# Conditioned transformer block with attention, feed-forward and linear attention passes

A Trainium2 kernel in raw Bass, and a series of changes to it. Each change is traced through the code, then its result is given.

After a setup pass, the kernel runs an attention pass, a feed-forward pass and a linear attention pass over rows kept in SBUF as `m.x_all`, two sequences of 64 tokens to a tile and 64 tiles in all. In each pass every compute engine calls `pipeline` with its own list of (lag, stage) pairs: at step s a stage of lag k handles tile s − k, and the stages of a step are issued in list order. Early and late steps are unrolled with known tile numbers, and the middle ones run in a `Fori` loop. Buffers have one, two or four slots by tile number; counting semaphores order a producer before its consumer, and `reuse` makes a writer wait until the tile that last held its slot is finished with. Many matmuls take bf16 high and low parts and sum the three products of `SPLITS` in fp32 PSUM.

## The inputs

The reference program's inputs, by name, type and shape:

~~~text
x: float32 [128, 64, 256]
cond_1024: float32 [128, 256]
L0_cond_mat_qkv_w: float32 [768, 256]
L0_cond_q_bias: float32 [256]
L0_cond_v_bias: float32 [256]
L0_cond_scale_mul: float32 [1, 16, 1, 1]
L0_cond_proj_w: float32 [256, 256]
L0_cond_proj_b: float32 [256]
L0_cond_ada_w: float32 [1536, 256]
L0_cond_ada_b: float32 [1536]
L0_cond_fc1_w: float32 [1024, 256]
L0_cond_fc1_b: float32 [1024]
L0_cond_fc2_w: float32 [256, 1024]
L0_cond_fc2_b: float32 [256]
L1_cond_norm_g: float32 [256]
L1_cond_norm_b: float32 [256]
L1_cond_Wq: float32 [256, 256]
L1_cond_bq: float32 [256]
L1_cond_Wk: float32 [256, 256]
L1_cond_bk: float32 [256]
L1_cond_Wv: float32 [256, 256]
L1_cond_bv: float32 [256]
L1_cond_emb_W: float32 [256, 512]
L1_cond_emb_b: float32 [512]
L1_cond_sn_g: float32 [256]
L1_cond_sn_b: float32 [256]
L1_cond_out_W: float32 [256, 256]
L1_cond_out_b: float32 [256]
~~~

## The kernel

This version passes the check below. Parts that the changes do not touch are left out, as marked.

~~~python
import itertools
import math
from contextlib import ExitStack
import numpy as np
import concourse.bass as bass
from concourse import mybir
ALU = mybir.AluOpType
ACT = mybir.ActivationFunctionType
F32 = mybir.dt.float32
BF16 = mybir.dt.bfloat16
X_AXIS = mybir.AxisListType.X
P = 128
B, L, C = 128, 64, 256
H = 16
HD = C // H
D_FF = 1024
NC_ = C // P
SEQ = P // L
TILES = B // SEQ
UNROLL = 4
GROUPS = TILES // UNROLL
HPC = P // HD
G_ = HPC // 2
HI, LO = 0, 1
SPLITS = ((HI, HI), (HI, LO), (LO, HI))
CHUNKED = "(c p) n -> p c n"
X_PARTS = (0, 1, 4, GROUPS)
LOG_100 = math.log(100.0)
LN2 = math.log(2.0)
class Tile:
# ... lines 31 to 33 left out
    def slot(self, slots):
        return self.u % slots
# ... lines 36 to 39 left out
    def rows(self, x):
        return x[:, bass.ds(self.j, 1), self.u]
def pipeline(eng, stages, tiles=TILES, unroll=UNROLL, reach=4):
    deepest = max(lag for lag, _ in stages)
    ahead = min(lag for lag, _ in stages)
    first = -(-(deepest + reach) // unroll)
    last = tiles // unroll + ahead // unroll
    def step(j, u, known):
        for lag, stage in stages:
            if known and not 0 <= unroll * j + u - lag < tiles:
                continue
            stage(Tile(j, u - lag, unroll))
    for s in range(unroll * (ahead // unroll), unroll * first):
        step(0, s, True)
    with eng.Fori(first, last) as j:
        for u in range(unroll):
            step(j, u, False)
    for s in range(unroll * last, tiles + deepest):
        step(0, s, True)
_COLUMNS = (("L0_cond_ada_b", 6 * NC_), ("L1_cond_emb_b", 2 * NC_), ("L1_cond_sn_g", NC_), ("L1_cond_sn_b", NC_),
# ... lines 60 to 71 left out
class Shared:
    def __init__(self, nc, ctx):
        def sb(name, shape, dt):
            return ctx.enter_context(nc.sbuf_tensor(name, shape, dt))
# ... lines 76 to 82 left out
        self.gammas = nc.dram_tensor("gammas", [B, 2 * C], F32, kind="Internal").ap()
        self.w_qkv = sb("w_qkv", [P, 2, NC_, 3 * C], BF16)
        self.w_proj = sb("w_proj", [P, NC_, C], F32)
        self.w_fc1 = sb("w_fc1", [P, 2, NC_, D_FF], BF16)
        self.w_fc2 = sb("w_fc2", [P, 2, D_FF // P, C], BF16)
        self.w_qvk3 = sb("w_qvk3", [P, 2, NC_, 3 * C], BF16)
        self.w_out3 = sb("w_out3", [P, NC_, C], F32)
        self.fc_full = sb("fc_full", [P, 2 * D_FF], F32)
        self.x_here = [ctx.enter_context(nc.semaphore(f"x_here{i}")) for i in range(3)]
        self.columns_here = ctx.enter_context(nc.semaphore("columns_here"))
        self.fc2_here = ctx.enter_context(nc.semaphore("fc2_here"))
        self.ff_here = ctx.enter_context(nc.semaphore("ff_here"))
        self.linear_here = ctx.enter_context(nc.semaphore("linear_here"))
# ... lines 96 to 114 left out
    def allocate_placed(self, nc, ctx):
        def sb(name, shape):
            return ctx.enter_context(nc.sbuf_tensor(name, shape, BF16))
# ... lines 118 to 120 left out
def setup(nc, m, x, cond, qkv_w, q_bias, v_bias, scale_mul, proj_w, proj_b, ada_w, ada_b, fc2_b,
          emb_w, out_b, columns):
    with ExitStack() as ctx:
        def sb(name, shape, dt=F32):
            return ctx.enter_context(nc.sbuf_tensor(name, shape, dt))
        def sem(name):
            return ctx.enter_context(nc.semaphore(name))
# ... lines 128 to 146 left out
        ps = [ctx.enter_context(nc.psum_tensor(f"set_ps{i}", [P, 512], F32)) for i in range(6)]
# ... lines 148 to 172 left out
        def load(eng, loads, signal):
            for to, source in loads:
                eng.dma_start(to, source, allow_slow_non_contiguous=True).then_inc(signal, 16)
        @block.sync
        def _(sp):
            load(sp, [(cond_sb[:], cond)], cond_here)
            load(sp, [(w_ada[:], ada_w.rearrange(CHUNKED, p=P))], ada_here)
            load(sp, [(m.x_all[:, X_PARTS[0]:X_PARTS[1]], x_tiles(x)[:, X_PARTS[0]:X_PARTS[1]])], m.x_here[0])
            load(sp, [(qkv_full[:], qkv_w.rearrange(CHUNKED, p=P))], qkv_here)
            load(sp, [(w_emb[:], emb_w.rearrange(CHUNKED, p=P))], emb_here)
            load(sp, [(m.w_proj[:], proj_w.rearrange(CHUNKED, p=P))], attention_here)
            sp.wait_ge(gammas_made, 1)
            sp.dma_start(m.gammas, gamma_rows[:]).then_inc(gammas_stored, 16)
            sp.wait_ge(gammas_stored, 16)
            part = slice(X_PARTS[1], X_PARTS[2])
            load(sp, [(m.x_all[:, part], x_tiles(x)[:, part])], m.x_here[1])
            sp.wait_ge(attention_here, 16 * 2)
        @block.scalar
        def _(act):
            load(act, [(head_scale[:], scale_mul.rearrange("a h b c -> (a b c) h").to_broadcast([P, H]))], heads_here)
            load(act, [(m.columns[:], columns)], m.columns_here)
            load(act, [(b_ada_row[:], row(ada_b[0:2 * C]))], ada_here)
            act.wait_ge(cond_here, 16)
            act.activation(cond_act[:], cond_sb[:], ACT.Silu).then_inc(silu_done, 1)
            load(act, [(bias_full[:, i * C:(i + 1) * C], row(b)) for i, b in enumerate((v_bias, proj_b, out_b))],
                 biases_here)
            load(act, [(m.b_qk[:, 0:C], row(q_bias))], attention_here)
            load(act, [(m.b_fc2[:], row(fc2_b))], m.ff_here)
            act.wait_ge(heads_made, 1)
            act.activation(head_exp[:], head_scale[:], ACT.Exp).then_inc(exp_done, 1)
            act.wait_ge(consts_made, 8)
            act.activation(m.norm_weight[:, 0:H], head_scale[:], ACT.Exp, scale=-2.0)
            act.wait_ge(qkv_here, 16)
            act.activation(m.w_qkv[:, HI], qkv_full[:], ACT.Copy).then_inc(qkv_hi_made, 1)
        @block.gpsimd
        def _(pool):
            pool.memset(m.ident[:], 0.0).then_inc(consts_made, 1)
            pool.memset(m.minus_half[:], -0.5).then_inc(consts_made, 1)
            pool.memset(m.b_qk[:, C:2 * C], 0.0).then_inc(consts_made, 1)
            pool.memset(m.log_256[:], 8 * LN2).then_inc(consts_made, 1)
            pool.memset(m.norm_weight[:], 1.0).then_inc(consts_made, 1)
            pool.memset(m.eps_norm3[:], 1e-5).then_inc(consts_made, 1)
            pool.memset(m.eps_ln[:], 1e-6).then_inc(consts_made, 1)
            pool.memset(m.same_head[:], 1.0).then_inc(consts_made, 1)
            pool.wait_ge(consts_made, 8)
            pool.affine_select(out=m.ident[:], in_=m.ident[:], compare_op=ALU.not_equal, fill=1.0, base=0,
                               pattern=[[-1, P]], channel_multiplier=1).then_inc(consts_made, 1)
            pool.affine_select(out=band[:].rearrange("p (h e) -> p h e", e=HD),
                               in_=m.same_head[:].rearrange("p (h e) -> p h e", e=HD), compare_op=ALU.is_ge, fill=0.0,
                               base=0, pattern=[[-HD, HPC], [0, HD]], channel_multiplier=1).then_inc(consts_made, 1)
            pool.wait_ge(consts_made, 10)
            pool.affine_select(out=m.same_head[:].rearrange("p (h e) -> p h e", e=HD),
                               in_=band[:].rearrange("p (h e) -> p h e", e=HD), compare_op=ALU.is_ge, fill=0.0,
                               base=HD - 1, pattern=[[HD, HPC], [0, HD]], channel_multiplier=-1).then_inc(consts_made, 1)
            pool.wait_ge(consts_made, 11)
            pool.memset(m.ones[:], 1.0).then_inc(rows_cleared, 1)
            pool.memset(m.bias_rows[:], 0.0).then_inc(rows_cleared, 1)
            pool.memset(m.v_pairs[:], 0.0)
            pool.memset(m.v_split[:, :, :, LO, :, 2 * HD:], 0.0)
            pool.memset(m.v_split[:, :, :, HI, :, 2 * HD:], 1.0)
            pool.wait_ge(rows_cleared, 2)
            pool.wait_ge(qkv_hi_made, 1)
            pool.tensor_tensor(m.w_qkv[:, LO], qkv_full[:], m.w_qkv[:, HI], ALU.subtract)
            pool.wait_ge(biases_split, 1)
            pool.tensor_copy(m.bias_rows[0:1, 0:3 * C], bias_high[0:1]).then_inc(rows_made, 1)
            pool.wait_ge(biases_split, 3)
            pool.wait_ge(rows_made, 1)
            pool.tensor_copy(m.bias_rows[32:33, 0:3 * C], bias_mid[32:33]).then_inc(rows_made, 1)
            pool.wait_ge(rows_made, 2)
        @block.tensor
        def _(pe):
            pe.wait_ge(consts_made, 9)
            pe.wait_ge(silu_done, 1)
            for c in range(NC_):
                last = pe.transpose(ps[0][:, c * P:(c + 1) * P], cond_act[:, c * P:(c + 1) * P], m.ident[:])
            last.then_inc(transposed, 1)
            pe.wait_ge(cond_t_made, 1)
            pe.wait_ge(ada_here, 16 * 2)
            for c in range(NC_):
                last = pe.matmul(ps[1][:, :], cond_t[:, c, :], w_ada[:, c, 0:2 * C], start=(c == 0), stop=(c == NC_ - 1))
            last.then_inc(products, 1)
            for k in range(8):
                for c in range(NC_):
                    last = pe.matmul(ps[2 + k // 4][:, (k % 4) * B:(k % 4 + 1) * B],
                                     w_ada[:, c, 2 * C + k * P:2 * C + (k + 1) * P], cond_t[:, c, :],
                                     start=(c == 0), stop=(c == NC_ - 1))
            last.then_inc(products, 1)
            pe.wait_ge(emb_here, 16)
            for k in range(4):
                for c in range(NC_):
                    last = pe.matmul(ps[4][:, k * B:(k + 1) * B], w_emb[:, c, k * P:(k + 1) * P], cond_t[:, c, :],
                                     start=(c == 0), stop=(c == NC_ - 1))
            last.then_inc(products, 1)
# ... lines 266 to 311 left out
def x_tiles(x):
    return x.rearrange("(j u s) l c -> (s l) j u c", s=SEQ, u=UNROLL)
def reuse(eng, sem, tile, slots, each=1):
    count = tile.since(slots, each)
    if count is not None:
        eng.wait_ge(sem, count)
# ... lines 318 to 324 left out
def attention_pass(nc, m, x, fc1_w, fc2_w):
    PAIRS = H // 2
    QUADS = PAIRS // 2
    VW = 2 * HD + 1
    FC1_AT, FC1_SPLIT, FC2_AT, FC2_SPLIT = 3, 7, 10, 14
    FIRST_OF_PART = [UNROLL * g for g in X_PARTS[:3]]
    with ExitStack() as ctx:
        def sb(name, shape, dt=F32, slots=2):
            return [ctx.enter_context(nc.sbuf_tensor(f"{name}{i}", shape, dt)) for i in range(slots)]
        def sem(name):
            return ctx.enter_context(nc.semaphore(name))
# ... lines 336 to 356 left out
        ps_x = ctx.enter_context(nc.psum_tensor("ps_x", [P, 512], F32))
        ps_qk = ctx.enter_context(nc.psum_tensor("ps_qk", [P, 512], F32))
        ps_v = ctx.enter_context(nc.psum_tensor("ps_v", [P, 512], F32))
        ps_qkt = ctx.enter_context(nc.psum_tensor("ps_qkt", [P, 512], F32))
        ps_s = ctx.enter_context(nc.psum_tensor("ps_s", [P, SEQ, PAIRS, L], F32))
        ps_o = ctx.enter_context(nc.psum_tensor("ps_o", [P, SEQ, 512], F32))
# ... lines 363 to 568 left out
        def _(pe):
# ... lines 570 to 613 left out
            def turn_qk(t):
# ... lines 615 to 619 left out
                last.then_inc(qk_turned, 1)
            def qkv(t):
                a = t.slot(2)
                pe.wait_ge(x1_lo_made, t.n + 1)
# ... lines 624 to 636 left out
                last.then_inc(qkv_done, 1)
            def turn_x(t):
                a = t.slot(2)
                pe.wait_ge(x_hat_made, t.n + 1)
# ... lines 641 to 647 left out
        def _(dve):
            def reduce_norms(t):
                a = t.slot(2)
                dve.wait_ge(squared, t.n + 1)
                reuse(dve, logs_made, t, 2)
                dve.tensor_reduce(norms[a][:], heads(squares[:]), X_AXIS, ALU.add).then_inc(norms_made, 1)
                dve.wait_ge(norms_made, t.n + 1)
                dve.scalar_tensor_tensor(norms[a][:], norms[a][:], 1e-24, m.norm_weight[:], ALU.max, ALU.mult
                                         ).then_inc(norms_weighted, 1)
            def modulate(t):
                a = t.slot(2)
                dve.wait_ge(x_hat_t, t.n + 1)
# ... lines 660 to 664 left out
                last.then_inc(x1_made, 1)
            def residual(t):
                a = t.slot(2)
                dve.wait_ge(proj_done, t.n + 1)
# ... lines 669 to 671 left out
            def v_low(t):
                a = t.slot(2)
                dve.wait_ge(v_hi_made, t.n + 1)
                reuse_v_split(dve, t)
                dve.tensor_tensor(v_of(t, LO), by_quad(ps_vv), v_of(t, HI), ALU.subtract).then_inc(v_lo_made, 1)
            def outputs(t):
                a = t.slot(2)
# ... lines 679 to 704 left out
            def qk_lo(t):
                a = t.slot(2)
                dve.wait_ge(qk_hi_made, t.n + 1)
                dve.tensor_tensor(qk_t[:, :, t.slot(4), LO].rearrange("p w c k -> p w (c k)"),
                                  ps_qkt[:, :].rearrange("p (w k) -> p w k", w=2),
                                  qk_t[:, :, t.slot(4), HI].rearrange("p w c k -> p w (c k)"), ALU.subtract).then_inc(qk_lo_made, 1)
            def hat(t):
                a = t.slot(2)
                dve.wait_ge(rstd_made, t.n + 1)
                reuse(dve, x_hat_t, t, 2)
                dve.tensor_scalar(x_hat[a][:, None, :], t.rows(m.x_all), mean_var[t.slot(4)][:, 0:1], rstd[t.slot(4)][:],
                                  ALU.subtract, ALU.mult).then_inc(x_hat_made, 1)
            def biases(t):
                a = t.slot(2)
                dve.wait_ge(qk_done, t.n + 1)
                reuse(dve, qk_hat_made, t, 2)
                dve.tensor_tensor(qk[a][:], ps_qk[:, :], m.b_qk[:], ALU.add).then_inc(qk_biased, 1)
            pipeline(dve, [(4, biases), (2, modulate), (4, v_low), (10, outputs), (4, reduce_norms),
                           (11, residual), (1, hat), (5, qk_lo), (-1, statistics), (0, aggregate)])
# ... lines 724 to 732 left out
def feed_forward_pass(nc, m, wq, wk, wv, bq, bk, bv, out_w):
    T = UNROLL
    BLOCKS = TILES // T
    F_CHUNKS = D_FF // P
    N = T * P
    with ExitStack() as ctx:
        def sb(name, shape, dt=F32, slots=2):
            return [ctx.enter_context(nc.sbuf_tensor(f"f_{name}{i}", shape, dt)) for i in range(slots)]
        def sem(name):
            return ctx.enter_context(nc.semaphore(f"f_{name}"))
        qvk3_full = m.fc_full[:, 0:NC_ * 3 * C].rearrange("p (c n) -> p c n", c=NC_)
        biases3 = sb("biases3", [P, 3 * C], F32, 1)[0]
        biases3_high, biases3_mid = m.w_qkv[:, HI, 0, :], m.w_qkv[:, HI, 1, :]
        b_norm3_wide = m.fc_full[:, 6 * C:6 * C + NC_ * P].rearrange("p (c n) -> p c n", c=NC_)
        minus_g_norm3 = sb("minus_g_norm3", [P, NC_], F32, 1)[0]
        stats = sb("stats", [P, T, 6])
        mean_var = sb("mean_var", [P, T, 2])
        rstd = sb("rstd", [P, T])
        x_hat = sb("x_hat", [P, T, C])
        x2 = sb("x2", [P, NC_, N], F32, 1)[0]
# ... lines 753 to 756 left out
        branch = sb("branch", [P, T, C])
        ps_t = ctx.enter_context(nc.psum_tensor("f_ps_t", [P, NC_, N], F32))
        ps_h = [ctx.enter_context(nc.psum_tensor(f"f_ps_h{i}", [P, N], F32)) for i in range(4)]
        ps_y = ctx.enter_context(nc.psum_tensor("f_ps_y", [P, T, C], F32))
        gain_here = [sem(f"gain_here{i}") for i in range(2)]
        qvk3_here = sem("qvk3_here")
        qvk3_hi_made = sem("qvk3_hi_made")
        norm3_widened = sem("norm3_widened")
        norm3_carried = sem("norm3_carried")
        biases3_summed = sem("biases3_summed")
        biases3_split = sem("biases3_split")
        stats_made = sem("stats_made")
        mean_made = sem("mean_made")
# ... lines 770 to 791 left out
        def by_block(a, t):
            a = a[:].rearrange("p c (b s) -> p c b s", s=T * SEQ)[:, :, bass.ds(t.n, 1), :]
            return a.rearrange("p c b s -> p c (b s)")[:, :, :, None].to_broadcast([P, NC_, T * SEQ, L])
        def run(eng, stages):
            pipeline(eng, stages, BLOCKS, 2, 2)
        @block.sync
        def _(sp):
            sp.dma_start(m.w_out3[:], out_w.rearrange(CHUNKED, p=P)).then_inc(m.linear_here, 16)
            for k, source in enumerate((wq, wv, wk)):
                sp.dma_start(qvk3_full[:, :, k * C:(k + 1) * C], source.rearrange(CHUNKED, p=P)).then_inc(qvk3_here, 16)
            for k, source in enumerate((bq, bv, bk)):
                sp.dma_start(biases3[:, k * C:(k + 1) * C], source[None, :].to_broadcast([P, C])).then_inc(qvk3_here, 16)
            sp.wait_ge(m.linear_here, 16)
        @block.gpsimd
        def _(pool):
            def shift(t):
                pool.wait_ge(x_scaled, t.n + 1)
                pool.tensor_tensor(x2[:].rearrange("p c (s l) -> p c s l", l=L),
                                   x2[:].rearrange("p c (s l) -> p c s l", l=L), by_block(m.shift2, t), ALU.add
                                   ).then_inc(x2_made, 1)
            def rstd_of(t):
                a = t.slot(2)
                reuse(pool, x_hat_made, t, 2, T)
                pool.wait_ge(mean_made, (t.n + 1) * T)
                pool.tensor_tensor(rstd[a][:], mean_var[a][:, :, 1], m.eps_ln[:].to_broadcast([P, T]), ALU.add
                                   ).then_inc(var_eps_made, 1)
                pool.wait_ge(var_eps_made, t.n + 1)
                pool.tensor_tensor(rstd[a][:], rstd[a][:], m.minus_half[:], ALU.pow).then_inc(rstd_made, 1)
            def update(t):
                if isinstance(t.n, int) and t.n == BLOCKS - 1:
                    return
                a = t.slot(2)
                pool.wait_ge(branch_made, t.n + 1)
                pool.wait_ge(gain_here[a], (t.j + 1) * 16 * SEQ)
                pool.tensor_tensor(branch[a][:], branch[a][:], gain[a][:], ALU.mult).then_inc(branch_gained, 1)
            def add(t):
                if isinstance(t.n, int) and t.n == BLOCKS - 1:
                    return
                a = t.slot(2)
                pool.wait_ge(branch_gained, t.n + 1)
                pool.tensor_tensor(rows(t), rows(t), branch[a][:], ALU.add).then_inc(x_updated, 1)
            def h_low_odd(t):
                a = t.slot(2)
                for f in range(1, F_CHUNKS, 2):
                    pool.wait_ge(h_made, t.n * F_CHUNKS + f + 1)
                    pool.tensor_tensor(h_split[a][:, LO, f], h[f % 4][:], h_split[a][:, HI, f], ALU.subtract
                                       ).then_inc(h_lo_odd, 1)
            run(pool, [(2, shift), (0, rstd_of), (5, update), (5, add), (3, h_low_odd)])
        @block.scalar
        def _(act):
            def load_gain(t):
                a = t.slot(2)
                reuse(act, branch_gained, t, 2)
                for s in range(SEQ):
                    source = gamma2[s:s + 1, bass.ds(t.n, 1), :, C:2 * C].rearrange("s b u n -> (s b) u n")
                    act.dma_start(gain[a][s * L:(s + 1) * L], source.to_broadcast([L, T, C])
                                  ).then_inc(gain_here[a], 16)
            def split_qvk3(t):
                if isinstance(t.n, int) and t.n == 2:
                    act.wait_ge(qvk3_here, 16 * 6)
                    act.wait_ge(norm3_widened, 2)
                    for c in range(NC_):
                        act.activation(m.w_qvk3[:, HI, c, 0:2 * C], qvk3_full[:, c, 0:2 * C], ACT.Identity,
                                       scale=m.g_norm3[:, c:c + 1]).then_inc(qvk3_hi_made, 1)
                        act.activation(m.w_qvk3[:, HI, c, 2 * C:3 * C], qvk3_full[:, c, 2 * C:3 * C], ACT.Identity,
                                       scale=minus_g_norm3[:, c:c + 1]).then_inc(qvk3_hi_made, 1)
            def x2_high(t):
                a = t.slot(2)
                act.wait_ge(x2_made, t.n + 1)
                reuse(act, fc1_done, t, 2, F_CHUNKS)
                act.activation(x2_split[a][:, HI], x2[:], ACT.Copy).then_inc(x2_hi_made, 1)
            def gelus(t):
                a = t.slot(2)
                reuse(act, fc2_done, t, 2, 2)
                for f in range(F_CHUNKS):
                    act.wait_ge(fc1_done, t.n * F_CHUNKS + f + 1)
                    if f >= 4 or not isinstance(t.n, int) or t.n > 0:
                        half_way = t.n * (F_CHUNKS // 2) + f // 2 - 1
                        act.wait_ge(h_lo_odd if f % 2 else h_lo_even, half_way)
                    act.activation(h_split[a][:, HI, f], ps_h[f % 4][:], ACT.Gelu, bias=m.b_fc1[:, f:f + 1])
                    act.activation(h[f % 4][:], ps_h[f % 4][:], ACT.Gelu, bias=m.b_fc1[:, f:f + 1]).then_inc(h_made, 1)
            run(act, [(4, load_gain), (2, x2_high), (3, gelus), (3, split_qvk3)])
        @block.tensor
        def _(pe):
# ... lines 876 to 888 left out
            def fc2_second(t):
                fc2(t, range(T // 2, T))
            def turn_x(t):
                a = t.slot(2)
                pe.wait_ge(x_hat_made, (t.n + 1) * T)
# ... lines 894 to 909 left out
            def carry_norm3(t):
                if isinstance(t.n, int) and t.n == 2:
                    pe.wait_ge(qvk3_here, 16 * 6)
                    pe.wait_ge(norm3_widened, 2)
                    pe.wait_ge(h_made, t.n * F_CHUNKS)
# ... lines 915 to 926 left out
        def _(dve):
# ... lines 928 to 934 left out
            def hat(t):
# ... lines 936 to 938 left out
                for i in range(T):
                    dve.tensor_scalar(x_hat[a][:, i], rows(t)[:, i], mean_var[a][:, i, 0:1], rstd[a][:, i:i + 1],
                                      ALU.subtract, ALU.mult).then_inc(x_hat_made, 1)
            def statistics(t):
                a = t.slot(2)
# ... lines 944 to 955 left out
            def x2_low(t):
                a = t.slot(2)
                dve.wait_ge(x2_hi_made, t.n + 1)
                reuse(dve, fc1_done, t, 2, F_CHUNKS)
                dve.tensor_tensor(x2_split[a][:, LO], x2[:], x2_split[a][:, HI], ALU.subtract).then_inc(x2_lo_made, 1)
            def last_residual(t):
                if not (isinstance(t.n, int) and t.n == BLOCKS - 1):
# ... lines 963 to 966 left out
                for k in range(2):
                    half = slice(k * T // 2, (k + 1) * T // 2)
                    dve.wait_ge(fc2_done, t.n * 2 + k + 1)
                    dve.tensor_tensor(branch[a][:, half], ps_y[:, half], m.b_fc2[:, None, :].to_broadcast([P, T // 2, C]),
                                      ALU.add).then_inc(last_branch_made, 1)
                    dve.wait_ge(last_branch_made, k + 1)
                    dve.tensor_tensor(branch[a][:, half], branch[a][:, half], gain[a][:, half], ALU.mult
                                      ).then_inc(last_branch_gained, 1)
                    dve.wait_ge(last_branch_gained, k + 1)
                    dve.tensor_tensor(rows(t)[:, half], rows(t)[:, half], branch[a][:, half], ALU.add)
            def residual(t):
                if isinstance(t.n, int) and t.n == BLOCKS - 1:
                    return
# ... lines 980 to 991 left out
            def widen_norm3(t):
                if isinstance(t.n, int) and t.n == 0:
                    dve.tensor_copy(b_norm3_wide, m.b_norm3[:, :, None].to_broadcast([P, NC_, P])
                                    ).then_inc(norm3_widened, 1)
                    dve.tensor_scalar(minus_g_norm3[:], m.g_norm3[:], -1.0, None, ALU.mult).then_inc(norm3_widened, 1)
            def split_qvk3(t):
                if isinstance(t.n, int) and t.n == 2:
                    dve.wait_ge(qvk3_hi_made, 2 * NC_)
                    for c in range(NC_):
                        for cols, g in ((slice(0, 2 * C), m.g_norm3), (slice(2 * C, 3 * C), minus_g_norm3)):
                            dve.scalar_tensor_tensor(m.w_qvk3[:, LO, c, cols], qvk3_full[:, c, cols], g[:, c:c + 1],
                                                     m.w_qvk3[:, HI, c, cols], ALU.mult, ALU.subtract)
            def carry_biases3(t):
                if isinstance(t.n, int) and t.n == 2:
                    dve.wait_ge(qvk3_here, 16 * 6)
                    dve.wait_ge(norm3_carried, 1)
                    dve.tensor_tensor(biases3[:, 0:2 * C], ps_h[0][:], biases3[:, 0:2 * C], ALU.add
# ... lines 1009 to 1017 left out
                    dve.tensor_copy(m.bias_rows[0:1, 3 * C:], biases3_high[0:1])
                    dve.tensor_tensor(biases3[:], biases3[:], biases3_high, ALU.subtract).then_inc(biases3_split, 1)
                    dve.wait_ge(biases3_split, 3)
                    dve.tensor_copy(biases3_mid, biases3[:]).then_inc(biases3_split, 1)
# ... lines 1022 to 1026 left out
def linear_pass(nc, m, cond, out):
    Y_LAG = 8
    Y_GAP = Y_LAG + 1
    NK = NC_ * SEQ
    with ExitStack() as ctx:
        def sb(name, shape, dt=F32, slots=2):
            return [ctx.enter_context(nc.sbuf_tensor(f"l_{name}{i}", shape, dt)) for i in range(slots)]
        def ps(name, shape):
            return ctx.enter_context(nc.psum_tensor(f"l_{name}", shape, F32))
        def sem(name):
            return ctx.enter_context(nc.semaphore(f"l_{name}"))
# ... lines 1038 to 1049 left out
        kv = sb("kv", [P, NC_, SEQ, P])
        y_stats = sb("y_stats", [P, 6])
        y_hat = sb("y_hat", [P, C])
        z_t = sb("z_t", [P, NC_, P])
        tanh = sb("tanh", [P, NC_, P])
        silu = sb("silu", [P, NC_, P])
        gate = sb("gate", [P, C], F32, 4)
        branch = sb("branch", [P, C])
        ps_xt = ps("ps_xt", [P, NC_, P])
        ps_qv = ps("ps_qv", [P, 2 * C])
        ps_k = ps("ps_k", [P, NC_, P])
        ps_kq = ps("ps_kq", [P, 2 * C])
        ps_kv = ps("ps_kv", [P, NC_, SEQ, P])
# ... lines 1063 to 1096 left out
        y_hat_made = sem("y_hat_made")
        y_turned = sem("y_turned")
        z_made = sem("z_made")
        tanh_made = sem("tanh_made")
        silu_product = sem("silu_product")
        silu_made = sem("silu_made")
        out_done = sem("out_done")
        branch_made = sem("branch_made")
        x_updated = sem("x_updated")
        stored = sem("stored")
        block = ctx.enter_context(nc.Block())
        gates = cond.rearrange("(j u s) n -> s j u n", s=SEQ, u=UNROLL)
        def k_of(a):
# ... lines 1110 to 1120 left out
        def _(sp):
            sp.wait_ge(stored, 16 * GROUPS)
        @block.gpsimd
        def _(pool):
            def add(t):
                a = t.slot(2)
                pool.wait_ge(branch_made, t.n + 1)
                pool.tensor_tensor(t.rows(m.x_all), t.rows(m.x_all), branch[a][:, None, :], ALU.add
                                   ).then_inc(x_updated, 1)
            def silus(t):
                a = t.slot(2)
                pool.wait_ge(tanh_made, t.n + 1)
                reuse(pool, out_done, t, 2)
                pool.tensor_tensor(silu[a][:], tanh[a][:], z_t[a][:], ALU.mult).then_inc(silu_product, 1)
                pool.wait_ge(silu_product, t.n + 1)
                pool.tensor_tensor(silu[a][:], silu[a][:], z_t[a][:], ALU.add).then_inc(silu_made, 1)
            def softmax(t):
                a = t.slot(2)
                pool.wait_ge(sums_inverted, t.n + 1)
                pool.tensor_tensor(k_of(kq[t.slot(4)]), k_of(kq[t.slot(4)]), by_token(sums[t.slot(4)][:, 0:NK]), ALU.mult
                                   ).then_inc(softmax_made, 1)
                pool.tensor_tensor(q_of(kq[t.slot(4)]), q_of(kq[t.slot(4)]), over_channels(sums[t.slot(4)][:, NK:]), ALU.mult
                                   ).then_inc(softmax_made, 1)
            def inverse_deviations(t):
                a = t.slot(2)
                first = isinstance(t.n, int) and t.n < Y_GAP
                pool.wait_ge(mean_made, t.n + 1)
                reuse(pool, x_hat_made, t, 2)
                if not first:
                    pool.wait_ge(y_mean_made, t.n + 1 - Y_GAP)
                power(a, slice(0, 1 if first else 2), t.n + 1)
            def last_inverse_deviations(t):
                if isinstance(t.n, int) and t.n + Y_GAP >= TILES:
                    pool.wait_ge(y_mean_made, t.n + 1)
                    reuse(pool, y_hat_made, t, 2)
                    power((t.n + Y_GAP) % 2, slice(1, 2), t.n + Y_GAP + 1)
            def power(a, which, nth):
                width = which.stop - which.start
                pool.tensor_tensor(rstd[a][:, which], mean_var[a][:, which, 1], m.eps_norm3[:].to_broadcast([P, width]),
                                   ALU.add).then_inc(var_eps_made, 1)
                pool.wait_ge(var_eps_made, nth)
                pool.tensor_tensor(rstd[a][:, which], rstd[a][:, which], m.minus_half[:, 0:width], ALU.pow
                                   ).then_inc(rstd_made, 1)
            pipeline(pool, [(5, softmax), (-1, inverse_deviations), (Y_LAG, last_inverse_deviations),
                            (10, silus), (12, add)])
        @block.scalar
        def _(act):
            def load_gate(t):
                reuse(act, branch_made, t, 4)
                for s in range(SEQ):
                    source = gates[s:s + 1, bass.ds(t.j, 1), t.u, :].rearrange("s j n -> (s j) n")
                    act.dma_start(gate[t.slot(4)][s * L:(s + 1) * L], source.to_broadcast([L, C])
                                  ).then_inc(gate_here[t.slot(4)], 16)
            def store(t):
                if t.u == UNROLL - 1:
                    act.wait_ge(x_updated, t.n + 1)
                    act.dma_start(x_tiles(out)[:, bass.ds(t.j, 1)], m.x_all[:, bass.ds(t.j, 1)]).then_inc(stored, 16)
            def modulate(t):
                a = t.slot(2)
                act.wait_ge(y_turned, t.n + 1)
                reuse(act, silu_made, t, 2)
                for c in range(NC_):
                    for s in range(SEQ):
                        act.activation(z_t[a][:, c, s * L:(s + 1) * L], ps_yt[:, c, s * L:(s + 1) * L], ACT.Identity,
                                       bias=by_seq(m.shift3, c, t, s), scale=by_seq(m.scale3, c, t, s)
                                       ).then_inc(z_made, 1)
            def tanhs(t):
                a = t.slot(2)
                act.wait_ge(z_made, (t.n + 1) * NK)
                act.activation(tanh[a][:], z_t[a][:], ACT.Tanh).then_inc(tanh_made, 1)
            def k_high(t):
                act.wait_ge(kq_turned, t.n + 1)
                reuse(act, kv_done, t, 4)
                act.activation(k_t[t.slot(4)][:, HI], ps_kq[:, 0:C], ACT.Copy).then_inc(k_hi_made, 1)
            def q_copy(t):
                reuse(act, y_done, t, 4)
                act.activation(q_t[t.slot(4)][:], ps_kq[:, C:2 * C], ACT.Copy).then_inc(q_t_made, 1)
            def q_exponentials(t):
                act.wait_ge(q_lowered, t.n + 1)
                act.activation(kq[t.slot(4)][:, C:2 * C], kq[t.slot(4)][:, C:2 * C], ACT.Exp).then_inc(q_exp_made, 1)
            def k_exponentials(t):
                a = t.slot(2)
                act.wait_ge(k_top_found, t.n + 1)
                reuse(act, kq_turned, t, 4)
                for c in range(NC_):
                    for s in range(SEQ):
                        i = c * SEQ + s
                        act.activation(kq[t.slot(4)][:, i * L:(i + 1) * L], ps_k[:, c, s * L:(s + 1) * L], ACT.Exp,
                                       bias=k_tops[a][:, c, s:s + 1], scale=-1.0, accum_out=sums[t.slot(4)][:, i:i + 1]
                                       ).then_inc(k_exp_made, 1)
            def v_high(t):
                a = t.slot(2)
                act.wait_ge(qv_done, t.n + 1)
                reuse(act, kv_done, t, 4)
                act.activation(v_split[t.slot(4)][:, HI], ps_qv[:, C:2 * C], ACT.Copy).then_inc(v_hi_made, 1)
            def x3_high(t):
                a = t.slot(2)
                act.wait_ge(x_turned, t.n + 1)
                reuse(act, k_done, t, 2)
                act.activation(x3_split[a][:, HI], ps_xt[:], ACT.Copy).then_inc(x3_hi_made, 1)
            pipeline(act, [(1, x3_high), (3, v_high), (9, load_gate), (5, k_high), (5, q_copy),
                           (3, k_exponentials), (9, modulate), (3, q_exponentials), (13, store),
                           (9, tanhs)])
        @block.tensor
        def _(pe):
            def project(t):
                a = t.slot(2)
                pe.wait_ge(silu_made, t.n + 1)
                reuse(pe, branch_made, t, 1)
                pe.matmul(ps_out[:], m.ones[:], m.rows_out3, start=True, stop=False)
                for c in range(NC_):
                    last = pe.matmul(ps_out[:], silu[a][:, c], m.w_out3[:, c], start=False, stop=(c == NC_ - 1))
                last.then_inc(out_done, 1)
            def turn_y(t):
                a = t.slot(2)
                pe.wait_ge(y_hat_made, t.n + 1)
                reuse(pe, z_made, t, 1, NK)
                for c in range(NC_):
                    last = pe.transpose(ps_yt[:, c], y_hat[a][:, c * P:(c + 1) * P], m.ident[:])
                last.then_inc(y_turned, 1)
            def q_kv(t):
                a = t.slot(2)
                pe.wait_ge(kv_masked, t.n + 1)
# ... lines 1244 to 1250 left out
            def k_v(t, s, signal):
# ... lines 1252 to 1257 left out
                last.then_inc(signal, 1)
            def k_v_first(t):
                pe.wait_ge(k_lo_made, t.n + 1)
                pe.wait_ge(v_lo_made, t.n + 1)
                reuse(pe, kv_masked, t, 1)
                k_v(t, 0, kv_first)
            def k_v_second(t):
                pe.wait_ge(kv_first, t.n + 1)
                k_v(t, 1, kv_done)
            def turn_kq(t):
                a = t.slot(2)
                pe.wait_ge(softmax_made, (t.n + 1) * 2)
# ... lines 1270 to 1272 left out
                    last = pe.transpose(ps_kq[:, k * P:(k + 1) * P], kq[t.slot(4)][:, k * P:(k + 1) * P], m.ident[:])
                last.then_inc(kq_turned, 1)
            def qkv(t):
                a = t.slot(2)
                pe.wait_ge(x3_lo_made, t.n + 1)
                reuse(pe, v_lo_made, t, 1)
                pe.matmul(ps_qv[:], m.ones[:], m.rows_qv3, start=True, stop=False)
                for i, (xs, ws) in enumerate(SPLITS):
                    for c in range(NC_):
                        last = pe.matmul(ps_qv[:], x3_split[a][:, xs, c], m.w_qvk3[:, ws, c, 0:2 * C],
                                         start=False, stop=(i == 2 and c == NC_ - 1))
                last.then_inc(qv_done, 1)
                reuse(pe, k_exp_made, t, 1, NK)
                for to in range(NC_):
                    cols = slice(2 * C + to * P, 2 * C + (to + 1) * P)
                    pe.matmul(ps_k[:, to], m.rows_k3[:, to * P:(to + 1) * P], m.ones[:], start=True, stop=False)
                    for i, (ws, xs) in enumerate(SPLITS):
                        for c in range(NC_):
                            last = pe.matmul(ps_k[:, to], m.w_qvk3[:, ws, c, cols], x3_split[a][:, xs, c],
                                             start=False, stop=(i == 2 and c == NC_ - 1))
                last.then_inc(k_done, 1)
            def turn_x(t):
                a = t.slot(2)
                pe.wait_ge(x_hat_made, t.n + 1)
                reuse(pe, x3_lo_made, t, 1)
                for c in range(NC_):
                    last = pe.transpose(ps_xt[:, c], x_hat[a][:, c * P:(c + 1) * P], m.ident[:])
                last.then_inc(x_turned, 1)
            pipeline(pe, [(6, k_v_first), (5, turn_kq), (0, turn_x), (6, k_v_second), (11, project), (2, qkv), (7, q_kv),
                          (Y_LAG, turn_y)])
        @block.vector
        def _(dve):
            def residual(t):
                a = t.slot(2)
                dve.wait_ge(out_done, t.n + 1)
                reuse(dve, x_updated, t, 2)
                dve.wait_ge(gate_here[t.slot(4)], (t.j + 1) * 16 * SEQ)
                dve.tensor_tensor(branch[a][:], ps_out[:], gate[t.slot(4)][:], ALU.mult).then_inc(branch_made, 1)
            def y_statistics(t):
                a = t.slot(2)
# ... lines 1313 to 1338 left out
            def total(t):
                dve.wait_ge(q_exp_made, t.n + 1)
                dve.wait_ge(k_exp_made, (t.n + 1) * NK)
                dve.tensor_reduce(sums[t.slot(4)][:, NK:], q_of(kq[t.slot(4)]), X_AXIS, ALU.add).then_inc(sums_made, 1)
                dve.wait_ge(sums_made, t.n + 1)
                dve.reciprocal(sums[t.slot(4)][:], sums[t.slot(4)][:]).then_inc(sums_inverted, 1)
# ... lines 1345 to 1357 left out
            def q_lower(t):
# ... lines 1359 to 1361 left out
                dve.tensor_tensor(q_of(kq[t.slot(4)]), ps_qv[:, 0:C].rearrange("p (h e) -> p h e", e=HD),
                                  over_channels(q_tops[a][:]), ALU.subtract).then_inc(q_lowered, 1)
            def v_low(t):
                reuse(dve, kv_done, t, 4)
                if not isinstance(t.n, int):
                    dve.wait_ge(y_stats_made, t.n + 4 - Y_LAG)
                dve.tensor_tensor(v_split[t.slot(4)][:, LO], ps_qv[:, C:2 * C], v_split[t.slot(4)][:, HI],
                                  ALU.subtract).then_inc(v_lo_made, 1)
            def statistics(t):
                a = t.slot(2)
# ... lines 1372 to 1381 left out
            def hat(t):
# ... lines 1383 to 1385 left out
                dve.tensor_scalar(x_hat[a][:, None, :], t.rows(m.x_all), mean_var[a][:, 0, 0:1], rstd[a][:, 0:1],
                                  ALU.subtract, ALU.mult).then_inc(x_hat_made, 1)
            def x3_low(t):
                a = t.slot(2)
                dve.wait_ge(x3_hi_made, t.n + 1)
                reuse(dve, k_done, t, 2)
                dve.tensor_tensor(x3_split[a][:, LO], ps_xt[:], x3_split[a][:, HI], ALU.subtract).then_inc(x3_lo_made, 1)
            pipeline(dve, [(-2, statistics), (1, x3_low), (3, k_maxima), (Y_LAG, y_statistics), (3, q_maxima),
                           (-1, aggregate), (3, q_lower), (3, v_low), (Y_LAG, y_aggregate),
                           (6, mask), (5, k_low), (-1, hat), (4, total), (Y_LAG, y_hats),
                           (11, residual)])
_INS = ["x", "cond_1024", "L0_cond_mat_qkv_w", "L0_cond_q_bias", "L0_cond_v_bias", "L0_cond_scale_mul",
        "L0_cond_proj_w", "L0_cond_proj_b", "L0_cond_ada_w", "L0_cond_ada_b", "L0_cond_fc1_w",
        "L0_cond_fc2_w", "L0_cond_fc2_b", "L1_cond_Wq", "L1_cond_bq",
        "L1_cond_Wk", "L1_cond_bk", "L1_cond_Wv", "L1_cond_bv", "L1_cond_emb_W", "L1_cond_out_W", "L1_cond_out_b"]
_TURNED = {"L0_cond_mat_qkv_w", "L0_cond_proj_w", "L0_cond_ada_w", "L0_cond_fc1_w", "L0_cond_fc2_w"}
def laid_out(name, a):
# ... lines 1403 to 1413 left out
def kernel(**inputs):
# ... lines 1415 to 1418 left out
    for name in _INS:
# ... lines 1420 to 1422 left out
        args.append(nc.dram_tensor(f"in_{name}", a.shape, mybir.dt.from_np(a.dtype), kind="ExternalInput").ap())
# ... lines 1424 to 1426 left out
    args.append(nc.dram_tensor("in_columns", columns.shape, F32, kind="ExternalInput").ap())
    args.append(nc.dram_tensor("out_0", (B, L, C), F32, kind="ExternalOutput").ap())
# ... lines 1429 to 1432 left out
~~~

## The check

Each version is built for the chip and then run in the instruction-level simulator with its race detector on. The run must end, and the outputs must be finite and agree with the reference within bounds. A version can fail by a data race (a PSUM bank conflict among them), a semaphore race, a deadlock, NaN or inf, wrong values, a read of memory that it has not written, or a refusal by the build. The simulator fills memory that was never written with NaN and refuses most reads of bytes that still belong to an earlier tile.

## Change 1, to the kernel above

~~~diff
--- before.py
+++ after.py
@@ -1298,7 +1298,7 @@
                 for c in range(NC_):
                     last = pe.transpose(ps_xt[:, c], x_hat[a][:, c * P:(c + 1) * P], m.ident[:])
                 last.then_inc(x_turned, 1)
-            pipeline(pe, [(6, k_v_first), (5, turn_kq), (0, turn_x), (6, k_v_second), (11, project), (2, qkv), (7, q_kv),
+            pipeline(pe, [(6, k_v_first), (5, turn_kq), (0, turn_x), (6, k_v_second), (12, project), (2, qkv), (7, q_kv),
                           (Y_LAG, turn_y)])
         @block.vector
         def _(dve):
@@ -1393,7 +1393,7 @@
             pipeline(dve, [(-2, statistics), (1, x3_low), (3, k_maxima), (Y_LAG, y_statistics), (3, q_maxima),
                            (-1, aggregate), (3, q_lower), (3, v_low), (Y_LAG, y_aggregate),
                            (6, mask), (5, k_low), (-1, hat), (4, total), (Y_LAG, y_hats),
-                           (11, residual)])
+                           (12, residual)])
 _INS = ["x", "cond_1024", "L0_cond_mat_qkv_w", "L0_cond_q_bias", "L0_cond_v_bias", "L0_cond_scale_mul",
         "L0_cond_proj_w", "L0_cond_proj_b", "L0_cond_ada_w", "L0_cond_ada_b", "L0_cond_fc1_w",
         "L0_cond_fc2_w", "L0_cond_fc2_b", "L1_cond_Wq", "L1_cond_bq",
~~~

The change moves `project` on the tensor engine and `residual` on the vector engine of `linear_pass` from lag 11 to lag 12. Two things are to be checked: whether `silus`, which waits on `out_done` for its two `silu` slots, and `project` can always both advance, and whether `add`, `store` and `load_gate` still meet `residual` with the right `branch` and `gate` slots.

`pipeline` gives a stage of lag k tile s − k at step s, so `silus(n)` stands at pool step n+10 and `project(n)` now at tensor step n+12. `reuse(pool, out_done, t, 2)` makes `silus(n)` wait for `project(n-2)`, at tensor step n+10. That needs `silus(n-2)` from pool step n+8 and `residual(n-3)` from vector step n+9. Ahead of it in its step stand `k_v_first(n+4)` and `k_v_second(n+4)`, fed from vector step n+9 or earlier, `turn_kq(n+5)`, whose `softmax(n+5)` is listed before `silus` on the pool engine, and `turn_x(n+10)`, fed by `hat(n+10)` at vector step n+9 and freed by `x3_low(n+9)` at vector step n+10, whose `x3_high(n+9)` is first in scalar step n+10. None of these waits leads back to `silus(n)`, so both stages advance.

`residual(n)`, last in vector step n+12, waits for `load_gate(n)` at scalar step n+9 and, through `reuse(dve, x_updated, t, 2)`, for `add(n-2)` at pool step n+10. `add(n)`, last in pool step n+12, waits for `branch_made` at n+1, and `store(n)` follows at scalar step n+13. `load_gate(n)` refills its `gate` slot after `residual(n-4)`, vector step n+8. The two `branch` slots and four `gate` slots stay correctly paired.

Verdict: it passes the check.

Result: the version passed the check.

## Change 2, to the kernel above

This one passes the check and is taken as given; a later change starts from it.

~~~diff
--- before.py
+++ after.py
@@ -743,6 +743,7 @@
         qvk3_full = m.fc_full[:, 0:NC_ * 3 * C].rearrange("p (c n) -> p c n", c=NC_)
         biases3 = sb("biases3", [P, 3 * C], F32, 1)[0]
         biases3_high, biases3_mid = m.w_qkv[:, HI, 0, :], m.w_qkv[:, HI, 1, :]
+        out3_full = sb("out3_full", [P, NC_, C], F32, 1)[0]
         b_norm3_wide = m.fc_full[:, 6 * C:6 * C + NC_ * P].rearrange("p (c n) -> p c n", c=NC_)
         minus_g_norm3 = sb("minus_g_norm3", [P, NC_], F32, 1)[0]
         stats = sb("stats", [P, T, 6])
@@ -760,6 +761,8 @@
         ps_y = ctx.enter_context(nc.psum_tensor("f_ps_y", [P, T, C], F32))
         gain_here = [sem(f"gain_here{i}") for i in range(2)]
         qvk3_here = sem("qvk3_here")
+        out3_here = sem("out3_here")
+        out3_hi_made = sem("out3_hi_made")
         qvk3_hi_made = sem("qvk3_hi_made")
         norm3_widened = sem("norm3_widened")
         norm3_carried = sem("norm3_carried")
~~~

## Change 3, on top of change 2

~~~diff
--- before.py
+++ after.py
@@ -86,7 +86,7 @@
         self.w_fc1 = sb("w_fc1", [P, 2, NC_, D_FF], BF16)
         self.w_fc2 = sb("w_fc2", [P, 2, D_FF // P, C], BF16)
         self.w_qvk3 = sb("w_qvk3", [P, 2, NC_, 3 * C], BF16)
-        self.w_out3 = sb("w_out3", [P, NC_, C], F32)
+        self.w_out3 = sb("w_out3", [P, 2, NC_, C], BF16)
         self.fc_full = sb("fc_full", [P, 2 * D_FF], F32)
         self.x_here = [ctx.enter_context(nc.semaphore(f"x_here{i}")) for i in range(3)]
         self.columns_here = ctx.enter_context(nc.semaphore("columns_here"))
@@ -799,12 +799,12 @@
             pipeline(eng, stages, BLOCKS, 2, 2)
         @block.sync
         def _(sp):
-            sp.dma_start(m.w_out3[:], out_w.rearrange(CHUNKED, p=P)).then_inc(m.linear_here, 16)
+            sp.dma_start(out3_full[:], out_w.rearrange(CHUNKED, p=P)).then_inc(out3_here, 16)
             for k, source in enumerate((wq, wv, wk)):
                 sp.dma_start(qvk3_full[:, :, k * C:(k + 1) * C], source.rearrange(CHUNKED, p=P)).then_inc(qvk3_here, 16)
             for k, source in enumerate((bq, bv, bk)):
                 sp.dma_start(biases3[:, k * C:(k + 1) * C], source[None, :].to_broadcast([P, C])).then_inc(qvk3_here, 16)
-            sp.wait_ge(m.linear_here, 16)
+            sp.wait_ge(qvk3_here, 16 * 6)
         @block.gpsimd
         def _(pool):
             def shift(t):
@@ -851,6 +851,8 @@
                                   ).then_inc(gain_here[a], 16)
             def split_qvk3(t):
                 if isinstance(t.n, int) and t.n == 2:
+                    act.wait_ge(out3_here, 16)
+                    act.activation(m.w_out3[:, HI], out3_full[:], ACT.Copy).then_inc(out3_hi_made, 1)
                     act.wait_ge(qvk3_here, 16 * 6)
                     act.wait_ge(norm3_widened, 2)
                     for c in range(NC_):
@@ -999,6 +1001,8 @@
                     dve.tensor_scalar(minus_g_norm3[:], m.g_norm3[:], -1.0, None, ALU.mult).then_inc(norm3_widened, 1)
             def split_qvk3(t):
                 if isinstance(t.n, int) and t.n == 2:
+                    dve.wait_ge(out3_hi_made, 1)
+                    dve.tensor_tensor(m.w_out3[:, LO], out3_full[:], m.w_out3[:, HI], ALU.subtract)
                     dve.wait_ge(qvk3_hi_made, 2 * NC_)
                     for c in range(NC_):
                         for cols, g in ((slice(0, 2 * C), m.g_norm3), (slice(2 * C, 3 * C), minus_g_norm3)):
@@ -1056,6 +1060,7 @@
         z_t = sb("z_t", [P, NC_, P])
         tanh = sb("tanh", [P, NC_, P])
         silu = sb("silu", [P, NC_, P])
+        silu_split = sb("silu_split", [P, 2, NC_, P], BF16)
         gate = sb("gate", [P, C], F32, 4)
         branch = sb("branch", [P, C])
         ps_xt = ps("ps_xt", [P, NC_, P])
@@ -1103,6 +1108,8 @@
         tanh_made = sem("tanh_made")
         silu_product = sem("silu_product")
         silu_made = sem("silu_made")
+        silu_hi_made = sem("silu_hi_made")
+        silu_lo_made = sem("silu_lo_made")
         out_done = sem("out_done")
         branch_made = sem("branch_made")
         x_updated = sem("x_updated")
@@ -1133,10 +1140,16 @@
             def silus(t):
                 a = t.slot(2)
                 pool.wait_ge(tanh_made, t.n + 1)
-                reuse(pool, out_done, t, 2)
+                reuse(pool, silu_lo_made, t, 2)
                 pool.tensor_tensor(silu[a][:], tanh[a][:], z_t[a][:], ALU.mult).then_inc(silu_product, 1)
                 pool.wait_ge(silu_product, t.n + 1)
                 pool.tensor_tensor(silu[a][:], silu[a][:], z_t[a][:], ALU.add).then_inc(silu_made, 1)
+            def silu_low(t):
+                a = t.slot(2)
+                pool.wait_ge(silu_hi_made, t.n + 1)
+                reuse(pool, out_done, t, 2)
+                pool.tensor_tensor(silu_split[a][:, LO], silu[a][:], silu_split[a][:, HI], ALU.subtract
+                                   ).then_inc(silu_lo_made, 1)
             def softmax(t):
                 a = t.slot(2)
                 pool.wait_ge(sums_inverted, t.n + 1)
@@ -1164,8 +1177,8 @@
                 pool.wait_ge(var_eps_made, nth)
                 pool.tensor_tensor(rstd[a][:, which], rstd[a][:, which], m.minus_half[:, 0:width], ALU.pow
                                    ).then_inc(rstd_made, 1)
-            pipeline(pool, [(5, softmax), (-1, inverse_deviations), (Y_LAG, last_inverse_deviations),
-                            (10, silus), (12, add)])
+            pipeline(pool, [(11, silu_low), (5, softmax), (-1, inverse_deviations), (Y_LAG, last_inverse_deviations),
+                            (10, silus), (13, add)])
         @block.scalar
         def _(act):
             def load_gate(t):
@@ -1198,6 +1211,11 @@
             def q_copy(t):
                 reuse(act, y_done, t, 4)
                 act.activation(q_t[t.slot(4)][:], ps_kq[:, C:2 * C], ACT.Copy).then_inc(q_t_made, 1)
+            def silu_high(t):
+                a = t.slot(2)
+                act.wait_ge(silu_made, t.n + 1)
+                reuse(act, out_done, t, 2)
+                act.activation(silu_split[a][:, HI], silu[a][:], ACT.Copy).then_inc(silu_hi_made, 1)
             def q_exponentials(t):
                 act.wait_ge(q_lowered, t.n + 1)
                 act.activation(kq[t.slot(4)][:, C:2 * C], kq[t.slot(4)][:, C:2 * C], ACT.Exp).then_inc(q_exp_made, 1)
@@ -1221,18 +1239,20 @@
                 act.wait_ge(x_turned, t.n + 1)
                 reuse(act, k_done, t, 2)
                 act.activation(x3_split[a][:, HI], ps_xt[:], ACT.Copy).then_inc(x3_hi_made, 1)
-            pipeline(act, [(1, x3_high), (3, v_high), (9, load_gate), (5, k_high), (5, q_copy),
-                           (3, k_exponentials), (9, modulate), (3, q_exponentials), (13, store),
+            pipeline(act, [(1, x3_high), (3, v_high), (10, load_gate), (5, k_high), (5, q_copy),
+                           (3, k_exponentials), (9, modulate), (3, q_exponentials), (10, silu_high), (14, store),
                            (9, tanhs)])
         @block.tensor
         def _(pe):
             def project(t):
                 a = t.slot(2)
-                pe.wait_ge(silu_made, t.n + 1)
+                pe.wait_ge(silu_lo_made, t.n + 1)
                 reuse(pe, branch_made, t, 1)
                 pe.matmul(ps_out[:], m.ones[:], m.rows_out3, start=True, stop=False)
-                for c in range(NC_):
-                    last = pe.matmul(ps_out[:], silu[a][:, c], m.w_out3[:, c], start=False, stop=(c == NC_ - 1))
+                for i, (zs, ws) in enumerate(SPLITS):
+                    for c in range(NC_):
+                        last = pe.matmul(ps_out[:], silu_split[a][:, zs, c], m.w_out3[:, ws, c],
+                                         start=False, stop=(i == 2 and c == NC_ - 1))
                 last.then_inc(out_done, 1)
             def turn_y(t):
                 a = t.slot(2)
~~~

The change splits `w_out3` and `silu` into bf16 high and low parts, makes `project` a three-product matmul, and shifts `load_gate`, `add` and `store` one step later. Two things are to be checked: whether both halves of `m.w_out3` are made from a landed `out3_full` before `project` reads them, and whether `silus`, `silu_high`, `silu_low` and `project` can never wait in a circle.

The first DMA on the sync queue of `feed_forward_pass` fills `out3_full` and raises `out3_here` by 16. Scalar `split_qvk3` waits for the full 16, writes `m.w_out3[:, HI]` and raises `out3_hi_made` to 1. Vector `split_qvk3` waits for that 1 and writes `m.w_out3[:, LO]`. On the tensor engine `project(0)` stands nine steps behind `qkv(0)`, which waits for `x3_lo_made`. Vector `x3_low(0)` raises that far behind the LO subtraction, and the Trainium skill's PSUM page calls the vector queue a strict FIFO. Both halves are ready.

`silus(n)` at pool step n+10 waits for `silu_low(n-2)`, pool step n+9, which had itself waited for `silu_high(n-2)`. `silu_high(n)`, scalar step n+10, waits for `silus(n)` and for `project(n-2)` at tensor step n+9. `silu_low(n)`, first in pool step n+11, waits for `silu_high(n)` and the same `project(n-2)`. `project(n)`, tensor step n+11, waits for `silu_low(n)`. Each edge leads to an earlier step, or to a stage of the same step whose own waits lead to earlier steps, so no circle closes. `residual(n)` at vector step n+11 needs `add(n-2)`, last in pool step n+11, which waits for `residual(n-2)`; the pool stages ahead of it wait for earlier steps or for vector stages listed before `residual`.

Verdict: it passes the check.

Result: the version passed the check.

## Change 4, on top of change 3

~~~diff
--- before.py
+++ after.py
@@ -1140,7 +1140,6 @@
             def silus(t):
                 a = t.slot(2)
                 pool.wait_ge(tanh_made, t.n + 1)
-                reuse(pool, silu_lo_made, t, 2)
                 pool.tensor_tensor(silu[a][:], tanh[a][:], z_t[a][:], ALU.mult).then_inc(silu_product, 1)
                 pool.wait_ge(silu_product, t.n + 1)
                 pool.tensor_tensor(silu[a][:], silu[a][:], z_t[a][:], ALU.add).then_inc(silu_made, 1)
@@ -1177,8 +1176,8 @@
                 pool.wait_ge(var_eps_made, nth)
                 pool.tensor_tensor(rstd[a][:, which], rstd[a][:, which], m.minus_half[:, 0:width], ALU.pow
                                    ).then_inc(rstd_made, 1)
-            pipeline(pool, [(11, silu_low), (5, softmax), (-1, inverse_deviations), (Y_LAG, last_inverse_deviations),
-                            (10, silus), (13, add)])
+            pipeline(pool, [(5, softmax), (-1, inverse_deviations), (Y_LAG, last_inverse_deviations),
+                            (10, silus), (11, silu_low), (13, add)])
         @block.scalar
         def _(act):
             def load_gate(t):
@@ -1321,7 +1320,7 @@
                 for c in range(NC_):
                     last = pe.transpose(ps_xt[:, c], x_hat[a][:, c * P:(c + 1) * P], m.ident[:])
                 last.then_inc(x_turned, 1)
-            pipeline(pe, [(6, k_v_first), (5, turn_kq), (0, turn_x), (6, k_v_second), (11, project), (2, qkv), (7, q_kv),
+            pipeline(pe, [(6, k_v_first), (5, turn_kq), (0, turn_x), (6, k_v_second), (12, project), (2, qkv), (7, q_kv),
                           (Y_LAG, turn_y)])
         @block.vector
         def _(dve):
@@ -1416,7 +1415,7 @@
             pipeline(dve, [(-2, statistics), (1, x3_low), (3, k_maxima), (Y_LAG, y_statistics), (3, q_maxima),
                            (-1, aggregate), (3, q_lower), (3, v_low), (Y_LAG, y_aggregate),
                            (6, mask), (5, k_low), (-1, hat), (4, total), (Y_LAG, y_hats),
-                           (11, residual)])
+                           (12, residual)])
 _INS = ["x", "cond_1024", "L0_cond_mat_qkv_w", "L0_cond_q_bias", "L0_cond_v_bias", "L0_cond_scale_mul",
         "L0_cond_proj_w", "L0_cond_proj_b", "L0_cond_ada_w", "L0_cond_ada_b", "L0_cond_fc1_w",
         "L0_cond_fc2_w", "L0_cond_fc2_b", "L1_cond_Wq", "L1_cond_bq",
~~~

The change drops the `silu_lo_made` wait from `silus`, puts `silu_low` after `silus` on the pool engine, and moves `project` and `residual` to lag 12. Two things are to be checked: whether `silu_high` and `silu_low` have finished with a `silu` slot before `silus` rewrites it, and whether `silu_high`'s `out_done` wait is always met by `project` at its new lag.

Within a pool step the order is now `softmax`, the two inverse-deviation stages, `silus`, `silu_low`, `add`. `silus(n)` at step n+10 rewrites the slot read by `silu_high(n-2)` and `silu_low(n-2)`. The first is finished, because `silu_low(n-2)` waited for `silu_hi_made`. The second, at step n+9, is covered only when `power` runs in step n+10 and `pool.wait_ge(var_eps_made, nth)` awaits a pool instruction behind it.

`inverse_deviations` ends with tile 63 at step 62, and `last_inverse_deviations` covers steps 63 to 71. At step 72 `silus(62)` writes `silu[0]`; its `tanh_made` wait leads back through `silu_high(61)` to `silus(61)`, issued just before `silu_low(60)`. No semaphore orders that read before the write. The GPSIMD page of the Trainium skill has each core finish its share of the same 16 partitions before starting the next instruction, so only the detector's rule is broken.

`silu_high(n)` waits for `project(n-2)` at tensor step n+10, fed by `silu_low(n-2)` at pool step n+9 and `residual(n-3)` at vector step n+9, so that wait is met. The race on `silu` remains.

Verdict: it fails with a data race.

Result: the version failed with a data race.

~~~text
RaceCondition: Single-core race (core 0)
WRITE(l_silu0) without proper synchronization with prior op READ(l_silu0) which is Pool instruction #1069, but this WRITE is only synchronized with Pool instructions through #1068.
Prior Instruction I-8252 :  PL TensorTensor wait:S[l_out_done]>=59 out=[dt.bfloat16@l_silu_split0_set+256:[[512, 128], [1, 256]]] in=[dt.float32@l_silu0_set:[[256, 128], [1, 256]], dt.bfloat16@l_silu_split0_set:[[512, 128], [1, 256]]] op=AluOpType.subtract  update:S[l_silu_lo_made]++1
Current Instruction I-8256 :  PL TensorTensor wait:S[l_tanh_made]>=63 out=[dt.float32@l_silu0_set:[[256, 128], [1, 256]]] in=[dt.float32@l_tanh0_set:[[256, 128], [1, 256]], dt.float32@l_z_t0_set:[[256, 128], [1, 256]]] op=AluOpType.mult  update:S[l_silu_product]++1
~~~
